# A change to a kernel

A Trainium2 kernel in raw Bass for eight cores. Each change is traced through the code before it is run; then its result is given, and at the end why.

## The inputs

The reference program's inputs, by name, type and shape, before any split over the cores:

~~~text
x: float32 [16, 512, 384]
adj: float32 [16, 512, 512]
L0_gnn_Wq: float32 [384, 384]
L0_gnn_Wk: float32 [384, 384]
L0_gnn_Wv: float32 [384, 384]
L0_gnn_bv: float32 [384]
L0_gnn_Wo: float32 [384, 384]
L0_gnn_bo: float32 [384]
L1_gnn_Wq: float32 [384, 384]
L1_gnn_bq: float32 [384]
L1_gnn_Wk: float32 [384, 384]
L1_gnn_bk: float32 [384]
L1_gnn_Wv: float32 [384, 384]
L1_gnn_bv: float32 [384]
L1_gnn_beta: float32 []
~~~

## The kernel

This version passes the check below. Parts that the changes do not touch are left out, as marked.

~~~python
from contextlib import ExitStack
from concourse import mybir
F32 = mybir.dt.float32
F32R = mybir.dt.float32r
ALU = mybir.AluOpType
ACT = mybir.ActivationFunctionType
P = 128
CORES = 8
ALL_GRAPHS = 16
B = ALL_GRAPHS // CORES
N, D, H = 512, 384, 12
HD = D // H
GH = P // HD
G = H // GH
C = N // P
HALF = N // 2
BLOCKS = 2 * G
WAVES = G * C
# ... lines 19 to 21 left out
WORK = 4
# ... lines 23 to 25 left out
DMA = 16
# ... lines 27 to 29 left out
PARTS = {"x": 1, "q": 1, "k": 2, "v": 2, "n": 1, "w": 1, "r": 1}
FREED_AFTER = {"t": 1, "x": 2, "q": 2, "k": 3, "v": 3, "n": 2, "r": 2, "w": 2}
FIRST_STEPS = [("q", 0), ("k", 0), 0, 1, 2, 3]
# ... lines 33 to 63 stand in the diff
    def __init__(self, layer, graph):
        self.layer, self.graph = layer, graph
    def before(self):
        return Unit(self.layer, self.graph - 1) if self.graph or not self.layer else Unit(0, B - 1)
LAST = Unit(1, B - 1)
class Signal:
    def __init__(self, sem, layer0=1, layer1=None):
        self.sem = sem
        self.per = (layer0, layer0 if layer1 is None else layer1)
    def at(self, unit, count):
        return unit.graph * self.per[unit.layer] + unit.layer * B * self.per[0] + count
    def begun(self, unit, count):
        return self.at(unit, count) > 0
def is_last(unit):
    return unit.layer == LAST.layer and unit.graph == LAST.graph
def place(t):
    wave = t // GH
# ... lines 81 to 87 stand in the diff
    return t - swaps_until(unit, t)
def two_layer_graph_attention(nc, x, x_turned, adj, wq0, wk0, wv0, bv0, wo0, bo0,
                              wq1, bq1, wk1, bk1, wv1, bv1, beta, out):
    with ExitStack() as ctx:
        def sb(name, shape, dt=F32):
            return ctx.enter_context(nc.sbuf_tensor(name, [P] + shape, dt))
        def signal(name, layer0=1, layer1=None):
            return Signal(ctx.enter_context(nc.semaphore(name)), layer0, layer1)
# ... lines 96 to 110 left out
        x_rows = sb("x_rows", [B, C, D])
        scratch = sb("scratch", [C, D])
        v_new = scratch
        out_rows = scratch
        spread = scratch[:].rearrange("p c d -> p (c d)").rearrange("p (g q) -> p g q", g=G)
        xT_hi = sb("xT_hi", [G, N], F32R)
        xT_lo = sb("xT_lo", [G, N], F32R)
# ... lines 118 to 128 stand in the diff
        rinv = sb("rinv", [C, H])
        oT = sb("oT", [G, N])
        stats = sb("stats", [C, 6])
        mean_var = sb("mean_var", [C, 2])
        var_eps = sb("var_eps", [C])
        rstd = sb("rstd", [C])
        ps_s = ctx.enter_context(nc.psum_tensor("ps_s", [P, GH, N], F32))
        ps_work = ctx.enter_context(nc.psum_tensor("ps_work", [P, WORK, N], F32))
# ... lines 137 to 142 left out
        w_pool_hi, w_pool_out = signal("w_pool_hi"), signal("w_pool_out")
# ... lines 144 to 147 left out
        xin_loaded = [signal(f"xin_loaded{i}") for i in range(B)]
        raw_loaded = signal("raw_loaded", 2 * DMA)
        scored = signal("scored", SLOTS_OF_UNIT)
        maxed = signal("maxed", SLOTS_OF_UNIT)
        expd = signal("expd", SLOTS_OF_UNIT)
# ... lines 153 to 159 stand in the diff
        spread_out = signal("spread_out", G, 0)
        bias_masked = signal("bias_masked", 0, C)
        bias_out = signal("bias_out", C)
        v_placed = signal("v_placed", G)
        att_hi_out, att_lo_out = signal("att_hi_out", G, 0), signal("att_lo_out", G, 0)
# ... lines 165 to 174 left out
        job_ready = {kind: signal(f"{kind}_ready", *counts) for kind, counts in per_job.items()}
        job_hi = {kind: signal(f"{kind}_hi_out", *per_job[kind]) for kind in "x"}
        job_out = {kind: signal(f"{kind}_out", *per_job[kind]) for kind in "qkvnr"}
        job_out |= {"w": summed, "x": signal("x_out", G, G)}
        def nodes(t, unit):
            return t[unit.graph].rearrange("(c p) d -> p c d", p=P)
        def features(t):
# ... lines 182 to 188 stand in the diff
        q_raw = wide(x_rows[:, 1].rearrange("p c d -> p (c d)")[:, 0:G * D])
        k_raw = wide(oT[:].rearrange("p g n -> p (g n)")[:, 0:G * D])
        one, rest, every = slice(0, P), slice(P, D), slice(0, D)
        q_scale = (float(D) ** -0.5, float(HD) ** -0.5)
# ... lines 193 to 196 left out
        def parts_of(i):
            _, m, columns, landed, factor = pieces[i]
# ... lines 199 to 205 left out
        def jobs_in(slot, own, post, nxt):
            whose_unit = {"own": own, "post": post, "next": nxt}
            return [(kind, whose_unit[whose], i, slot - start)
                    for kind, whose, i, start in SCHEDULES[own.layer, own.graph] if start <= slot < start + PARTS[kind]]
        def jobs_done(slot, own, post, nxt):
            return [(kind, unit, i) for kind, unit, i, part in jobs_in(slot, own, post, nxt)
                    if part == PARTS[kind] - 1]
# ... lines 213 to 223 stand in the diff
            taken, until, holder = {}, [0] * WORK, [None] * WORK
            def take(kind, unit, i, freed):
                seat = min(range(WORK), key=lambda n: until[n])
                taken[key(kind, unit, i)] = seat, holder[seat]
                until[seat], holder[seat] = freed, (kind, unit, i)
            for n, step in enumerate(first_steps()):
                if not isinstance(step, int):
                    take(*step, n - 100)
            slots_before = [0]
            def unit(own, post, nxt):
                for slot in range(SLOTS_OF_UNIT):
# ... lines 235 to 249 stand in the diff
        def coming(slot, own, nxt):
            unit, t = (own, slot + GH) if slot + GH < SLOTS_OF_UNIT else (nxt, slot + GH - SLOTS_OF_UNIT)
            return None if unit is None else (unit, t)
        seat_of = seats()
        def seat(kind, unit, i):
            return ps_work[:, seat_of[key(kind, unit, i)][0]]
        def seat_left(kind, unit, i):
            before = seat_of[key(kind, unit, i)][1]
            if before is None:
                return None
# ... lines 260 to 267 stand in the diff
            def load_weight(i):
                source, _, columns, landed, _ = pieces[i]
                sp.dma_start(landed[:, :, columns], features(source)[:, :, columns]).then_inc(w_loaded[i].sem, DMA)
            def load_raw_weight(i):
                if i > SECOND_PIECES:
                    sp.wait_ge(w_pool_out.sem, i - FIRST_PIECES)
                load_weight(i)
            def load_adj(unit, half):
                if bias_out.begun(unit, 2 * half):
                    sp.wait_ge(bias_out.sem, bias_out.at(unit, 2 * half))
                sp.dma_start(adj_raw, nodes(adj, unit)[:, 2 * half:2 * half + 2, :]).then_inc(raw_loaded.sem, DMA)
            def load_xin(graph):
                sp.dma_start(x_rows[:, graph], nodes(x, Unit(0, graph))).then_inc(xin_loaded[graph].sem, DMA)
            def store(unit):
# ... lines 282 to 299 stand in the diff
                if starting:
# ... lines 301 to 307 stand in the diff
                if switching:
                    sp.wait_ge(bias_out.sem, bias_out.at(own, C))
# ... lines 310 to 334 stand in the diff
            for t in range(G):
                sp.dma_start(xT_raw[:, t], x_turned[0, P * t:P * t + P]).then_inc(xT_loaded[t].sem, DMA)
            load_adj(first, 0)
            for i in (2, 3, 4):
                load_weight(i)
            sp.dma_start(bv_row[:, 0, :], bv0.partition_broadcast(P)).then_inc(setup_loaded.sem, DMA)
            sp.dma_start(bv_row[:, 1, :], bv1.partition_broadcast(P)).then_inc(setup_loaded.sem, DMA)
            sp.dma_start(bo_row[:], bo0.partition_broadcast(P)).then_inc(setup_loaded.sem, DMA)
            sp.dma_start(beta_col[:], beta.partition_broadcast(P)).then_inc(setup_loaded.sem, DMA)
            sp.dma_start(bq_col[:], bq1.rearrange("(g p) -> p g", p=P),
                         allow_slow_non_contiguous=True).then_inc(setup_loaded.sem, DMA)
            sp.dma_start(bk_col[:], bk1.rearrange("(g p) -> p g", p=P),
                         allow_slow_non_contiguous=True).then_inc(setup_loaded.sem, DMA)
# ... lines 348 to 351 left out
            sp.wait_ge(stored.sem, B * C * DMA)
        @block.gpsimd
        def _(pool):
# ... lines 355 to 381 left out
            def make_bias(unit, c):
                raw_rows, to = adj_raw[:, c % 2, :], bias[:, c, :]
                before, covered = unit.before(), GH * (WAVES - C + c + 1)
# ... lines 385 to 392 left out
            def att_lo_part(unit, g):
                pool.wait_ge(att_hi_out.sem, att_hi_out.at(unit, g + 1))
                pool.tensor_tensor(attT_lo[:, g, :], oT[:, g, :], attT_hi[:, g, :].bitcast(F32),
                                   ALU.subtract).then_inc(att_lo_out.sem, 1)
            def add_output_bias(unit):
                rows = x_rows[:, unit.graph]
                pool.wait_ge(xin_loaded[unit.graph].sem, DMA)
                pool.tensor_tensor(rows, rows, bo_row[:, None, :].to_broadcast([P, C, D]), ALU.add)\
                    .then_inc(bo_added.sem, 1)
            def add_residual(unit, chunks):
                rows = x_rows[:, unit.graph]
                for c in chunks:
                    pool.wait_ge(job_out["n"].sem, job_out["n"].at(unit, c + 1))
                    pool.tensor_tensor(rows[:, c, :], out_rows[:, c, :], rows[:, c, :], ALU.add)\
                        .then_inc(summed.sem, 1)
            def invert_deviation(unit, done, chunks):
                pool.wait_ge(var_out.sem, var_out.at(unit, done))
                pool.tensor_tensor(rstd[:, chunks], var_eps[:, chunks], pow_col[:, chunks], ALU.pow)\
                    .then_inc(rstd_out.sem, 1)
            def spread_inverse(unit, g):
                pool.wait_ge(inverted.sem, inverted.at(unit, 2 * g + 2))
                at = (slice(None), slice(None), slice(GH * g, GH * g + GH), None)
                pool.tensor_tensor(spread[:, g].rearrange("p (c h d) -> p c h d", c=C, h=GH),
                                   rinv[at].to_broadcast([P, C, GH, HD]), live_row[at].to_broadcast([P, C, GH, HD]),
# ... lines 417 to 427 stand in the diff
                switching = nxt is not None and nxt.layer != own.layer
                if post is None:
# ... lines 430 to 438 left out
                elif post.layer == 0:
                    pool.wait_ge(v_placed.sem, v_placed.at(own, G))
# ... lines 441 to 466 left out
            pool.affine_select(out=ident[:], in_=ident[:], compare_op=ALU.not_equal, fill=1.0, base=0,
                               pattern=[[-1, P]], channel_multiplier=1).then_inc(setup_pool.sem, 1)
            for c in range(2):
                make_bias(Unit(0, 0), c)
            split_weight(3)
            split_weight(4)
# ... lines 473 to 479 stand in the diff
        def _(pe):
            def products(ps, a, b, part, of):
                terms = [(s, m, t) for s, m in ((a[0], b[0]), (a[0], b[1]), (a[1], b[0])) for t in range(G)]
                size = -(-len(terms) // of)
                for k, (s, m, t) in enumerate(terms):
                    if k // size == part:
                        mm = pe.matmul(ps, s(t), m(t), start=(k == 0), stop=(k == len(terms) - 1))
                return mm
            def cols(tile, *at):
                lead, (a, b) = at[:-1], at[-1]
                return lambda t: tile[(slice(None), *lead, t, slice(a, b))]
            def first_query_product(ps_job):
# ... lines 492 to 498 left out
                for t in range(G):
                    pe.wait_ge(job_out["x"].sem, t + 1)
                    mm = pe.matmul(ps_job, w_hi[:, 0, t, 0:P], xT_lo[:, t, :], start=False, stop=(t == G - 1))
                return mm
            def job(kind, unit, i, part, ps_job):
                of = PARTS[kind]
                w, xT = (w_hi, w_lo), (xT_hi, xT_lo)
                if kind == "x":
                    if i == 0:
                        pe.wait_ge(normed.sem, normed.at(Unit(0, unit.graph), C))
                    for c in range(C):
                        mm = pe.transpose(ps_job[:, P * c:P * c + P], x_rows[:, unit.graph, c, P * i:P * i + P],
                                          ident[:])
                elif kind in "qk":
                    m = "qk".index(kind)
                    if kind == "q" and i == unit.layer == unit.graph == 0:
                        mm = first_query_product(ps_job)
                    else:
                        pe.wait_ge(job_out["x"].sem, job_out["x"].at(unit, G))
                        if unit.layer or i:
                            pe.wait_ge(w_pool_out.sem, 5 + m if unit.layer else 1 + m)
                        else:
                            pe.wait_ge(first_lo_out.sem, 1 + m)
                        mm = products(ps_job, [cols(t, m, (P * i, P * i + P)) for t in w],
                                      [cols(t, (0, N)) for t in xT], part, of)
                elif kind == "v":
                    if i == 0 and part == 0:
                        pe.wait_ge(job_out["x"].sem, job_out["x"].at(unit, G))
                        weights_split, count = (w_pool_out, 4) if unit.layer else (first_lo_out, 3)
                        pe.wait_ge(weights_split.sem, count)
                    mm = products(ps_job[:, 0:D], [cols(t, (P * i, P * i + P)) for t in xT],
# ... lines 530 to 536 stand in the diff
                    pe.wait_ge(spread_out.sem, spread_out.at(unit, i + 1))
                    for c in range(C):
                        mm = pe.transpose(ps_job[:, P * c:P * c + P], spread[:, i, P * c:P * c + P], ident[:])
                elif kind == "w":
                    if i == 0:
                        pe.wait_ge(w_pool_out.sem, 3)
                        pe.wait_ge(att_lo_out.sem, att_lo_out.at(unit, G))
                    mm = products(ps_job[:, 0:D], [cols(t, (P * i, P * i + P)) for t in (attT_hi, attT_lo)],
                                  [cols(t, (0, D)) for t in (wo_hi, wo_lo)], part, of)
                if part == of - 1:
                    mm.then_inc(job_ready[kind].sem, 1)
            def wait_for_seat(kind, unit, i):
                left = seat_left(kind, unit, i)
                if left is not None:
                    pe.wait_ge(*left)
# ... lines 552 to 555 left out
            def score(unit, wave):
                g, c = wave // C, wave % C
                if c == 0:
                    pe.wait_ge(job_out["q"].sem, job_out["q"].at(unit, g + 1))
                    pe.wait_ge(job_out["k"].sem, job_out["k"].at(unit, g + 1))
                for t in range(GH * wave, GH * wave + GH):
# ... lines 562 to 565 left out
                    pe.matmul(ps_s[:, t % GH, :], q_sb[rows, g, P * c:P * c + P], k_sb[rows, g, :], start=True,
                              stop=True, tile_position=(HD * h, 0)).then_inc(scored.sem, 1)
            def turn(unit, t):
                wait_for_seat("t", unit, t)
                pe.wait_ge(expd.sem, expd.at(unit, t + 1))
                to = seat("t", unit, t)
                for kc in range(C):
# ... lines 573 to 596 stand in the diff
                    if scoring is not None and slot % GH == 0:
# ... lines 598 to 607 stand in the diff
            for step in first_steps():
                if step == 0:
                    score(Unit(0, 0), 0)
                elif not isinstance(step, int):
# ... lines 612 to 619 stand in the diff
        def _(act):
            def split_weight(i):
                hi, _, landed, factor = parts_of(i)
                act.wait_ge(w_loaded[i].sem, DMA)
                act.activation(hi, landed, ACT.Copy, scale=factor).then_inc(first_hi_out.sem, 1)
            def job(kind, unit, i):
# ... lines 626 to 628 left out
                act.wait_ge(job_ready[kind].sem, job_ready[kind].at(unit, i + 1))
                if kind == "v":
                    if i == 0 and v_placed.begun(unit, 0):
                        act.wait_ge(v_placed.sem, v_placed.at(unit, 0))
# ... lines 633 to 642 left out
                before, to, col = unit.before(), *{"q": (q_sb, bq_col), "k": (k_sb, bk_col)}[kind]
                if scored.begun(before, GH * C * (i + 1)):
                    act.wait_ge(scored.sem, scored.at(before, GH * C * (i + 1)))
                if unit.layer:
                    done = act.activation(to[:, i, :], ps_job, ACT.Identity, bias=col[:, i:i + 1])
                else:
                    done = act.activation(to[:, i, :], ps_job, ACT.Copy)
                done.then_inc(job_out[kind].sem, 1)
            def att_hi_part(unit, own, g):
                act.wait_ge(job_ready["k"].sem, job_ready["k"].at(own, G))
                act.wait_ge(job_out["r"].sem, job_out["r"].at(unit, g + 1))
                act.activation(attT_hi[:, g, :], oT[:, g, :], ACT.Copy).then_inc(att_hi_out.sem, 1)
            def exponentials(unit, t):
                b, _, _, c, h = place(t)
                if t % (2 * GH) == 0:
                    if inverted.begun(unit, b - RING + 1):
                        act.wait_ge(inverted.sem, inverted.at(unit, b - RING + 1))
                act.wait_ge(maxed.sem, maxed.at(unit, t + 1))
                act.activation(probs[:, t // GH % HELD, t % GH, :], minus_s[:, t // GH % HELD, t % GH, :], ACT.Exp,
# ... lines 662 to 683 stand in the diff
                        for todo in jobs_done(slot - 1, own, post, nxt):
# ... lines 685 to 695 stand in the diff
                    if scoring is not None:
                        exponentials(*scoring)
            split_weight(0)
            split_weight(1)
            for t in range(G):
                act.wait_ge(xT_loaded[t].sem, DMA)
                act.activation(xT_hi[:, t, :], xT_raw[:, t, :], ACT.Copy).then_inc(xT_first_hi.sem, 1)
# ... lines 703 to 707 left out
                    job(*step)
            act.wait_ge(first_lo_out.sem, 3)
# ... lines 710 to 716 stand in the diff
                dve.sem_inc(waits_carried.sem, 1)
            def split_weight(i):
# ... lines 719 to 726 left out
            def maxima(unit, t):
                b, g, half, c, h = place(t)
                if t % GH == 0 and g == 0:
                    dve.wait_ge(bias_out.sem, bias_out.at(unit, 2 * half + c + 1))
# ... lines 731 to 735 left out
            def invert(unit, b):
                g, half = b // 2, b % 2
                at = (slice(None), slice(2 * half, 2 * half + 2), slice(GH * g, GH * g + GH))
                dve.wait_ge(expd.sem, expd.at(unit, 2 * GH * (b + 1)))
                before = unit.before()
                if b == 0 and not before.layer and before.graph >= 0:
                    dve.wait_ge(spread_out.sem, spread_out.at(before, G))
                s, m = sums[:, b % RING], minus_max[:, b % RING]
                if unit.layer:
                    dve.reciprocal(rinv[at], s).then_inc(inverted.sem, 1)
                    return
                dve.reciprocal(rinv[at], s).then_inc(inverting.sem, 1)
                dve.tensor_scalar(live_row[at], s, float(N), None, ALU.is_equal).then_inc(inverting.sem, 1)
                dve.wait_ge(inverting.sem, inverting.at(unit, 3 * b + 2))
                dve.scalar_tensor_tensor(live_row[at], m, 0.0, live_row[at], ALU.is_equal,
                                         ALU.mult).then_inc(inverting.sem, 1)
                dve.wait_ge(inverting.sem, inverting.at(unit, 3 * b + 3))
# ... lines 753 to 763 stand in the diff
                dve.wait_ge(summed.sem, summed.at(unit, c + 1))
                dve.bn_stats(stats[:, c, :], x_rows[:, unit.graph, c, :]).then_inc(stats_out.sem, 1)
            def job(kind, unit, i):
                if kind in "vqk":
                    return
                ps_job = seat(kind, unit, i)
                if kind == "x":
                    dve.wait_ge(job_hi[kind].sem, job_hi[kind].at(unit, i + 1))
                    dve.tensor_tensor(xT_lo[:, i, :], ps_job, xT_hi[:, i, :].bitcast(F32),
                                      ALU.subtract).then_inc(job_out[kind].sem, 1)
                    return
                dve.wait_ge(job_ready[kind].sem, job_ready[kind].at(unit, i + 1))
                if kind == "n":
                    if i % 2 == 0:
                        dve.wait_ge(inverted.sem, inverted.at(unit, BLOCKS - 1 + i // 2))
                    if i == 0:
                        dve.wait_ge(v_placed.sem, v_placed.at(unit, G if is_last(unit) else 2 * G))
                    dve.tensor_tensor(out_rows[:, i, :].rearrange("p (h d) -> p h d", h=H),
                                      ps_job[:, 0:D].rearrange("p (h d) -> p h d", h=H),
                                      rinv[:, i, :, None].to_broadcast([P, H, HD]),
                                      ALU.mult).then_inc(job_out["n"].sem, 1)
# ... lines 785 to 792 stand in the diff
                        dve.wait_ge(bo_added.sem, bo_added.at(unit, 1))
                    rows = x_rows[:, unit.graph, i, :]
                    dve.tensor_tensor(rows, ps_job[:, 0:D], rows, ALU.add).then_inc(summed.sem, 1)
                    row_stats(unit, i)
            def layer_norm_mean(unit, first, end):
                dve.wait_ge(stats_out.sem, stats_out.at(unit, end))
                carry_wait()
                for c in range(first, end):
                    dve.bn_aggr(mean_var[:, c, :], stats[:, c, :]).then_inc(mean_out.sem, 1)
                dve.wait_ge(mean_out.sem, mean_out.at(unit, end))
                dve.tensor_scalar(var_eps[:, first:end], mean_var[:, first:end, 1], LN_EPS, None, ALU.add)\
                    .then_inc(var_out.sem, 1)
            def layer_norm(unit, c, done=1):
                dve.wait_ge(rstd_out.sem, rstd_out.at(unit, done))
# ... lines 807 to 841 left out
            for t in range(G):
                dve.wait_ge(xT_first_hi.sem, t + 1)
                dve.tensor_tensor(xT_lo[:, t, :], xT_raw[:, t, :], xT_hi[:, t, :].bitcast(F32),
                                  ALU.subtract).then_inc(job_out["x"].sem, 1)
# ... lines 846 to 849 left out
                else:
                    job(*step)
# ... lines 852 to 865 stand in the diff
_INS = ["x", "x_turned", "adj", "L0_gnn_Wq", "L0_gnn_Wk", "L0_gnn_Wv", "L0_gnn_bv", "L0_gnn_Wo", "L0_gnn_bo",
        "L1_gnn_Wq", "L1_gnn_bq", "L1_gnn_Wk", "L1_gnn_bk", "L1_gnn_Wv", "L1_gnn_bv", "L1_gnn_beta"]
# ... lines 868 to 889 left out
~~~

## The check

Each version is built for the chip and then run in the instruction-level simulator with its race detector on. The run must end, and the outputs must be finite and agree with the reference within bounds. A version can fail by a data race, a semaphore race, a deadlock, NaN or inf, wrong values, a read of memory that it has not written, or a refusal by the build. The simulator fills memory that was never written with NaN and refuses most reads of bytes that still belong to an earlier tile. The race detector takes semaphore waits and drains, with what follows from them, as order. Queue order serves between TensorE's matmuls and transposes, except in the row-tile case below; on another engine it does not order a compute instruction's write after an earlier compute instruction's read, whatever the distance. It also counts as data races, when nothing orders them, two engines on one PSUM bank and 32-partition quadrant, reads included; two matmuls from different row tiles of one tiling mode into one bank and quadrant; and two Pool instructions in which different Q7 cores both read or both write the same 16 partitions, the cores being counted from each operand's start partition. A wait on an engine's compute instruction covers its earlier compute instructions. Most reads of SBUF or PSUM bytes last written under another tensor's name are refused, padding included.

## Change 1, to the kernel above

~~~diff
--- before.py
+++ after.py
@@ -33,31 +33,31 @@
 SCHEDULES = {
     (0, 0): [
         ("v", "own", 0, 0), ("v", "own", 1, 2), ("q", "own", 1, 4), ("v", "own", 2, 5), ("k", "own", 1, 7),
-        ("v", "own", 3, 8), ("q", "own", 2, 12), ("k", "own", 2, 15), ("q", "next", 0, 27), ("k", "next", 0, 30),
-        ("v", "next", 0, 31), ("v", "next", 1, 34), ("k", "next", 1, 40), ("q", "next", 1, 42),
-        ("v", "next", 2, 45), ("v", "next", 3, 45)],
+        ("v", "own", 3, 8), ("q", "own", 2, 13), ("k", "own", 2, 17), ("q", "next", 0, 25), ("k", "next", 0, 28),
+        ("v", "next", 0, 32), ("v", "next", 1, 35), ("v", "next", 2, 38), ("q", "next", 1, 40),
+        ("v", "next", 3, 42), ("k", "next", 1, 45)],
     (0, 1): [
-        ("r", "post", 0, 7), ("q", "own", 2, 8), ("r", "post", 1, 9), ("k", "own", 2, 10),
-        ("r", "post", 2, 11), ("w", "post", 0, 16), ("w", "post", 1, 16), ("w", "post", 2, 17),
-        ("w", "post", 3, 18), ("x", "next", 0, 27), ("x", "next", 1, 28), ("x", "next", 2, 29),
-        ("q", "next", 0, 32), ("k", "next", 0, 33), ("v", "next", 0, 35), ("v", "next", 1, 37),
-        ("v", "next", 2, 41), ("v", "next", 3, 41), ("q", "next", 1, 43), ("k", "next", 1, 45)],
+        ("q", "own", 2, 5), ("r", "post", 0, 9), ("r", "post", 1, 10), ("k", "own", 2, 11), ("r", "post", 2, 13),
+        ("w", "post", 0, 18), ("w", "post", 1, 20), ("w", "post", 2, 21),
+        ("w", "post", 3, 22), ("x", "next", 0, 31), ("x", "next", 1, 32), ("x", "next", 2, 33),
+        ("q", "next", 0, 34), ("k", "next", 0, 36), ("v", "next", 0, 38), ("v", "next", 1, 40),
+        ("v", "next", 2, 41), ("v", "next", 3, 43), ("q", "next", 1, 45), ("k", "next", 1, 46)],
     (1, 0): [
-        ("r", "post", 0, 7), ("r", "post", 1, 8), ("q", "own", 2, 9), ("k", "own", 2, 9), ("r", "post", 2, 12),
-        ("w", "post", 0, 16), ("w", "post", 1, 17), ("w", "post", 2, 18), ("w", "post", 3, 19),
-        ("x", "next", 0, 27), ("x", "next", 1, 28), ("x", "next", 2, 29), ("q", "next", 0, 32),
-        ("k", "next", 0, 32), ("v", "next", 0, 35), ("v", "next", 1, 36), ("v", "next", 2, 39),
-        ("q", "next", 1, 39), ("v", "next", 3, 42), ("k", "next", 1, 45)],
+        ("q", "own", 2, 5), ("r", "post", 0, 9), ("r", "post", 1, 10), ("k", "own", 2, 11), ("r", "post", 2, 13),
+        ("w", "post", 0, 18), ("w", "post", 1, 20), ("w", "post", 2, 21), ("w", "post", 3, 22),
+        ("x", "next", 0, 31), ("x", "next", 1, 32), ("x", "next", 2, 33), ("q", "next", 0, 34),
+        ("k", "next", 0, 36), ("v", "next", 0, 38), ("v", "next", 1, 40), ("v", "next", 2, 41),
+        ("v", "next", 3, 43), ("q", "next", 1, 45), ("k", "next", 1, 46)],
     (1, 1): [
-        ("n", "post", 0, 7), ("n", "post", 1, 8), ("n", "post", 2, 9), ("n", "post", 3, 11),
-        ("q", "own", 2, 14), ("k", "own", 2, 16), ("n", "own", 0, 46), ("n", "own", 1, 46)],
+        ("q", "own", 2, 5), ("k", "own", 2, 9), ("n", "post", 0, 14), ("n", "post", 1, 16), ("n", "post", 2, 18),
+        ("n", "post", 3, 20)],
 }
-SPLIT_ATTENDED = (12, 13, 14)
+SPLIT_ATTENDED = (14, 15, 16)
 BIAS_SLOTS = (36, 40, 44, 47)
-NORM_SLOT = (21, 14)
-NORMED_SLOT = (23, 24)
-WEIGH_AT = (5, 5, 5, 5)
-O_COPY_AT = 7
+NORM_SLOT = (25, 23)
+NORMED_SLOT = (27, 32)
+WEIGH_AT = (8, 10)
+O_COPY_AT = 12
 HEADS = ((2, 3, 0, 1), (0, 1, 2, 3))
 SWAPPED = 2
 class Unit:
@@ -81,7 +81,15 @@
     block, c = wave // 2, wave % 2
     return block, block // 2, block % 2, c, HEADS[c][t % GH]
 def swapped_on_dve(unit, t):
-    return t % GH < SWAPPED and not (is_last(unit) and t // (2 * GH) == BLOCKS - 1)
+    return t % GH < SWAPPED and moves(unit, t // (GH * C))
+def moves(unit, g):
+    return not (is_last(unit) and g == G - 1)
+def nth_group(unit, g):
+    return G * (B * unit.layer + unit.graph) + g
+def chunk_of(h, half, swapped):
+    return 2 * half + ((h < SWAPPED) if swapped else (h >= SWAPPED))
+def row_of(h, half):
+    return GH * half + (h + SWAPPED) % GH
 def swaps_until(unit, t):
     return sum(swapped_on_dve(unit, n) for n in range(t))
 def turns_until(unit, t):
@@ -118,11 +126,14 @@
         attT_hi, attT_lo = xT_hi, xT_lo
         q_sb = sb("q_sb", [G, N])
         k_sb = sb("k_sb", [G, N])
-        v_sb = sb("v_sb", [G, C, P])
+        v_sb = sb("v_sb", [G + 1, C, P])
         minus_s = sb("minus_s", [HELD, GH, N])
         probs = minus_s
-        probsT = sb("probsT", [2, C, 2, GH, C, HD])
-        swapped = sb("swapped", [2, C, 2 * SWAPPED, C, HD])
+        turned_probs = sb("turned_probs", [2, C, GH, 2, P])
+        moved_probs = sb("moved_probs", [C, 2 * GH, C, HD])
+        late_probs = moved_probs[:].rearrange("p a r c q -> p (a r c q)")\
+            .rearrange("p (c h e q) -> p c h e q", c=C, h=GH, e=2)
+        swapped = sb("swapped", [2, C, 2 * GH, C, HD])
         minus_max = sb("minus_max", [RING, 2, GH])
         sums = sb("sums", [RING, 2, GH])
         live_row = sb("live_row", [C, H])
@@ -153,7 +164,7 @@
         turned = signal("turned", SLOTS_OF_UNIT // 2)
         turned_out = signal("turned_out", SLOTS_OF_UNIT // 2)
         swap_out = signal("swap_out", SLOTS_OF_UNIT // 2)
-        moved = [signal(f"moved{i}", G * C * C * DMA) for i in range(2)]
+        moved = [signal(f"moved{i}") for i in range(2)]
         o_ready, o_out = signal("o_ready", BLOCKS), signal("o_out", BLOCKS)
         inverting = signal("inverting", 3 * BLOCKS, 0)
         inverted = signal("inverted", BLOCKS)
@@ -182,7 +193,7 @@
             return t.rearrange("(t p) n -> p t n", p=P)
         def wide(tile):
             return tile.rearrange("p (t n) -> p t n", t=G)
-        first_raw = probsT[:].rearrange("p b a e h c q -> p (b a e h c q)")
+        first_raw = turned_probs[:].rearrange("p b c h e q -> p (b c h e q)")
         xT_raw = wide(first_raw[:, 0:G * N])
         v_raw = wide(first_raw[:, G * N:G * N + G * D])
         xT_next_raw = wide(scratch[:].rearrange("p c d -> p (c d)"))
@@ -213,11 +224,11 @@
         def first_steps():
             return [step if step in range(GH) else (step[0], Unit(0, 0), step[1]) for step in FIRST_STEPS]
         def last_jobs():
-            return [("n", LAST, i) for i in range(C // 2, C)]
-        def weighed_at(slot, own, post):
-            if slot > 2 * GH:
-                return own, slot // (2 * GH) - 1
-            return None if post is None else (post, BLOCKS - 1)
+            return [("n", LAST, i) for i in range(C)]
+        def weighed_at(slot, own, post, at):
+            if slot >= GH * C:
+                return (own, slot // (GH * C) - 1) if slot % (GH * C) == at else None
+            return (post, G - 1) if post is not None and slot == at else None
         def key(kind, unit, i):
             return kind, unit.layer, unit.graph, i
         def seats():
@@ -235,15 +246,15 @@
                     now = slots_before[0] + slot
                     if not swapped_on_dve(own, slot):
                         take("t", own, slot, now + FREED_AFTER["t"])
-                    weighed = weighed_at(slot, own, post)
-                    if slot % (2 * GH) == WEIGH_AT[0] and weighed is not None:
+                    weighed = weighed_at(slot, own, post, WEIGH_AT[0])
+                    if weighed is not None:
                         take("o", *weighed, now - WEIGH_AT[0] + O_COPY_AT + 0.9)
                     for kind, its_unit, i, part in jobs_in(slot, own, post, nxt):
                         if part == 0:
                             take(kind, its_unit, i, now + FREED_AFTER[kind])
                 slots_before[0] += SLOTS_OF_UNIT
             units(unit)
-            take("o", LAST, BLOCKS - 1, slots_before[0] + 1)
+            take("o", LAST, G - 1, slots_before[0] + 1)
             for n, (kind, its_unit, i) in enumerate(last_jobs()):
                 take(kind, its_unit, i, slots_before[0] + 2 + n)
             return taken
@@ -260,8 +271,9 @@
             kind, unit, i = before
             if kind == "t":
                 return turned_out.sem, turned_out.at(unit, turns_until(unit, i + 1))
-            done = o_out if kind == "o" else job_out[kind]
-            return done.sem, done.at(unit, i + 1)
+            if kind == "o":
+                return o_out.sem, o_out.at(unit, 2 * (i + 1))
+            return job_out[kind].sem, job_out[kind].at(unit, i + 1)
         block = ctx.enter_context(nc.Block())
         @block.sync
         def _(sp):
@@ -282,18 +294,18 @@
                 for c in range(C):
                     sp.wait_ge(normed.sem, normed.at(unit, c + 1))
                     sp.dma_start(out[unit.graph, P * c:P * c + P], x_rows[:, unit.graph, c]).then_inc(stored.sem, DMA)
-            def move_block(unit, b):
-                if is_last(unit) and b == BLOCKS - 1:
+            def move_group(unit, g):
+                if not moves(unit, g):
                     return
-                sp.wait_ge(swap_out.sem, swap_out.at(unit, swaps_until(unit, 2 * GH * (b + 1))))
-                if o_ready.begun(unit, b - 1):
-                    sp.wait_ge(o_ready.sem, o_ready.at(unit, b - 1))
-                to = probsT[:, b % 2].rearrange("p a e h c q -> p a (e h c q)")
+                parity = nth_group(unit, g) % 2
+                sp.wait_ge(swap_out.sem, swap_out.at(unit, 2 * GH * (g + 1)))
+                if o_ready.begun(unit, 2 * g):
+                    sp.wait_ge(o_ready.sem, o_ready.at(unit, 2 * g))
                 for a in range(C):
                     for kq in range(C):
-                        sp.dma_start(to[HD * kq:HD * kq + HD, a, SWAPPED * P:3 * SWAPPED * P],
-                                     swapped[HD * a:HD * a + HD, b % 2, kq].rearrange("p h c q -> p (h c q)"))\
-                            .then_inc(moved[b % 2].sem, DMA)
+                        sp.dma_start(moved_probs[HD * kq:HD * kq + HD, a].rearrange("p r c q -> p (r c q)"),
+                                     swapped[HD * a:HD * a + HD, parity, kq].rearrange("p r c q -> p (r c q)"))\
+                            .then_inc(moved[parity].sem, DMA)
             def unit(own, post, nxt):
                 starting = post is None
                 switching = nxt is not None and nxt.layer != own.layer
@@ -301,7 +313,6 @@
                     sp.wait_ge(w_pool_out.sem, 1)
                     sp.wait_ge(first_lo_out.sem, 1)
                     load_weight(5)
-                move_block(own, 0)
                 if starting:
                     sp.wait_ge(v_placed.sem, v_placed.at(own, G))
                     sp.dma_start(xT_next_raw, features(x_turned[1])).then_inc(xT_next_loaded.sem, DMA)
@@ -310,25 +321,23 @@
                     load_raw_weight(6)
                 elif nxt is not None:
                     load_adj(nxt, 0)
-                move_block(own, 1)
+                if not starting:
+                    move_group(post, G - 1)
+                move_group(own, 0)
                 if starting:
                     sp.wait_ge(w_pool_out.sem, 3)
                     load_xin(1)
                 if switching:
                     load_raw_weight(7)
-                move_block(own, 2)
-                if switching:
                     load_raw_weight(8)
-                move_block(own, 3)
+                move_group(own, 1)
                 if post is not None and post.layer:
                     store(post)
-                if switching:
-                    sp.wait_ge(w_pool_out.sem, 6)
-                    load_adj(nxt, 0)
-                move_block(own, 4)
                 if nxt is not None:
+                    if switching:
+                        sp.wait_ge(w_pool_out.sem, 6)
+                        load_adj(nxt, 0)
                     load_adj(nxt, 1)
-                move_block(own, 5)
             first = Unit(0, 0)
             load_weight(0)
             load_weight(1)
@@ -417,11 +426,11 @@
                                    ALU.mult).then_inc(spread_out.sem, 1)
             def place_values(unit, g):
                 pool.wait_ge(job_out["v"].sem, job_out["v"].at(unit, C))
-                before = unit.before()
-                if o_ready.begun(before, 2 * g + 2):
-                    pool.wait_ge(o_ready.sem, o_ready.at(before, 2 * g + 2))
+                n = nth_group(unit, g)
+                if n > G:
+                    pool.wait_ge(o_ready.sem, 2 * (n - G))
                 cols = slice(P * g, P * g + P)
-                pool.tensor_tensor(v_sb[:, g], v_new[:, :, cols],
+                pool.tensor_tensor(v_sb[:, n % (G + 1)], v_new[:, :, cols],
                                    bv_row[:, unit.layer, None, cols].to_broadcast([P, C, P]),
                                    ALU.add).then_inc(v_placed.sem, 1)
             def unit(own, post, nxt):
@@ -473,7 +482,6 @@
             pool.wait_ge(setup_loaded.sem, 6 * DMA)
             pool.tensor_scalar(bq_col[:], bq_col[:], q_scale[1], None, ALU.mult).then_inc(setup_scaled.sem, 1)
             units(unit)
-            add_residual(LAST, range(C // 2))
             invert_deviation(LAST, 1, slice(0, C // 2))
             invert_deviation(LAST, 2, slice(C // 2, C))
         @block.tensor
@@ -530,7 +538,7 @@
                                   [cols(t, 2, (0, D)) for t in w], part, of)
                 elif kind == "n":
                     if i % 2 == 0:
-                        pe.wait_ge(o_out.sem, o_out.at(unit, BLOCKS - 1 + i // 2))
+                        pe.wait_ge(o_out.sem, o_out.at(unit, BLOCKS - 1 + i // 2 if is_last(unit) else BLOCKS))
                     for g in range(G):
                         mm = pe.transpose(ps_job[:, P * g:P * g + P], oT[:, g, P * i:P * i + P], ident[:])
                 elif kind == "r":
@@ -573,24 +581,40 @@
                     mm = pe.transpose(to[:, P * kc:P * kc + P], probs[:, t // GH % HELD, t % GH, P * kc:P * kc + P],
                                       ident[:])
                 mm.then_inc(turned.sem, 1)
-            def weigh_values(unit, b, kc):
-                g, half = b // 2, b % 2
-                if half == 0 and kc == 0:
+            def value(g, kc, h):
+                return v_sb[:, g % (G + 1), kc, HD * h:HD * h + HD]
+            def sum_at(unit, g, h):
+                return seat("o", unit, g)[HD * h:HD * h + HD].rearrange("p (e c q) -> p e c q", e=2, c=2)
+            def weigh_turned(unit, g):
+                pe.wait_ge(v_placed.sem, v_placed.at(unit, g + 1))
+                pe.wait_ge(turned_out.sem, turned_out.at(unit, turns_until(unit, GH * C * (g + 1))))
+                wait_for_seat("o", unit, g)
+                for kc in range(C):
+                    for h in range(GH):
+                        mm = pe.matmul(sum_at(unit, g, h)[:, :, chunk_of(h, 0, False)], value(nth_group(unit, g), kc, h),
+                                       turned_probs[:, nth_group(unit, g) % 2, kc, h], start=(kc == 0),
+                                       stop=(kc == C - 1))
+                mm.then_inc(o_ready.sem, 1)
+            def weigh_moved(unit, g):
+                n = nth_group(unit, g)
+                pe.wait_ge(moved[n % 2].sem, C * C * DMA * (n // 2 + 1))
+                for kc in range(C):
+                    for h in range(GH):
+                        of = moved_probs[:].rearrange("p a (e r) c q -> p e r c a q", e=2)
+                        mm = pe.matmul(sum_at(unit, g, h)[:, :, chunk_of(h, 0, True)], value(nth_group(unit, g), kc, h),
+                                       of[:, :, row_of(h, 0), kc], start=(kc == 0), stop=(kc == C - 1))
+                mm.then_inc(o_ready.sem, 1)
+            def weigh_late(unit, g, half):
+                if half == 0:
                     pe.wait_ge(v_placed.sem, v_placed.at(unit, g + 1))
-                if kc == 0:
-                    end = 2 * GH * (b + 1)
-                    pe.wait_ge(turned_out.sem, turned_out.at(unit, turns_until(unit, end)))
-                    if not (is_last(unit) and b == BLOCKS - 1):
-                        pe.wait_ge(moved[b % 2].sem, moved[b % 2].at(unit, C * C * DMA * (b // 2 + 1)))
-                    wait_for_seat("o", unit, b)
-                to = seat("o", unit, b)
-                for h in range(GH):
-                    mm = pe.matmul(to[HD * h:HD * h + HD, HALF * half:HALF * half + HALF],
-                                   v_sb[:, g, kc, HD * h:HD * h + HD],
-                                   probsT[:, b % 2, :, :, h, kc, :].rearrange("p a e q -> p e a q"),
-                                   start=(kc == 0), stop=(kc == C - 1))
-                if kc == C - 1:
-                    mm.then_inc(o_ready.sem, 1)
+                    wait_for_seat("o", unit, g)
+                pe.wait_ge(turned_out.sem, turned_out.at(unit, turns_until(unit, GH * C * g + 2 * GH * (half + 1))))
+                for of, swapped_set in ((turned_probs[:, nth_group(unit, g) % 2], False), (late_probs, True)):
+                    for kc in range(C):
+                        for h in range(GH):
+                            mm = pe.matmul(sum_at(unit, g, h)[:, half, chunk_of(h, 0, swapped_set)], value(nth_group(unit, g), kc, h),
+                                           of[:, kc, h, half], start=(kc == 0), stop=(kc == C - 1))
+                mm.then_inc(o_ready.sem, 1)
             def unit(own, post, nxt):
                 for slot in range(SLOTS_OF_UNIT):
                     scoring = coming(slot, own, nxt)
@@ -598,10 +622,10 @@
                         score(scoring[0], scoring[1] // GH)
                     if not swapped_on_dve(own, slot):
                         turn(own, slot)
-                    weighed = weighed_at(slot, own, post)
-                    if weighed is not None:
-                        for kc in [kc for kc, at in enumerate(WEIGH_AT) if at == slot % (2 * GH)]:
-                            weigh_values(*weighed, kc)
+                    for weigh, at in zip((weigh_turned, weigh_moved), WEIGH_AT):
+                        weighed = weighed_at(slot, own, post, at)
+                        if weighed is not None:
+                            weigh(*weighed)
                     for todo in jobs_in(slot, own, post, nxt):
                         side_job(*todo)
             pe.wait_ge(setup_pool.sem, 6)
@@ -612,8 +636,8 @@
                     for part in range(PARTS[step[0]]):
                         side_job(*step, part)
             units(unit)
-            for kc in range(C):
-                weigh_values(LAST, BLOCKS - 1, kc)
+            for half in range(2):
+                weigh_late(LAST, G - 1, half)
             for todo in last_jobs():
                 side_job(*todo, 0)
         @block.scalar
@@ -662,22 +686,26 @@
                                bias=minus_max[:, b % RING, c, h:h + 1], scale=-1.0,
                                accum_out=sums[:, b % RING, c, h:h + 1]).then_inc(expd.sem, 1)
             def turned_copy(unit, t):
-                b, _, _, c, h = place(t)
-                if o_ready.begun(unit, b - 1):
-                    act.wait_ge(o_ready.sem, o_ready.at(unit, b - 1))
+                b, g, half, c, h = place(t)
+                late = t % GH < SWAPPED
+                if late and o_ready.begun(unit, 2 * g):
+                    act.wait_ge(o_ready.sem, o_ready.at(unit, 2 * g))
+                elif o_ready.begun(unit, 2 * g - 3):
+                    act.wait_ge(o_ready.sem, o_ready.at(unit, 2 * g - 3))
                 act.wait_ge(turned.sem, turned.at(unit, turns_until(unit, t + 1)))
-                act.activation(probsT[:, b % 2, :, c, h], seat("t", unit, t).rearrange("p (c a q) -> p a c q", c=C, a=C),
+                to = late_probs if late else turned_probs[:, nth_group(unit, g) % 2]
+                act.activation(to[:, :, h, half], seat("t", unit, t).rearrange("p (c q) -> p c q", c=C),
                                ACT.Copy).then_inc(turned_out.sem, 1)
-            def o_copy(unit, b):
-                g, half = b // 2, b % 2
+            def o_copy(unit, g, halves=slice(0, 2)):
                 before = unit.before()
-                act.wait_ge(o_ready.sem, o_ready.at(unit, b + 1))
+                act.wait_ge(o_ready.sem, o_ready.at(unit, 2 * g + halves.stop))
                 if before.layer and g == 0:
-                    act.wait_ge(job_ready["n"].sem, job_ready["n"].at(before, 2 * half + 2))
-                elif not before.layer and half == 0 and att_lo_out.begun(before, g + 1):
+                    act.wait_ge(job_ready["n"].sem, job_ready["n"].at(before, C))
+                elif not before.layer and att_lo_out.begun(before, g + 1):
                     act.wait_ge(att_lo_out.sem, att_lo_out.at(before, g + 1))
-                cols = slice(HALF * half, HALF * half + HALF)
-                act.activation(oT[:, g, cols], seat("o", unit, b)[:, cols], ACT.Copy).then_inc(o_out.sem, 1)
+                cols = slice(HALF * halves.start, HALF * halves.stop)
+                act.activation(oT[:, g, cols], seat("o", unit, g)[:, cols], ACT.Copy)\
+                    .then_inc(o_out.sem, halves.stop - halves.start)
             def unit(own, post, nxt):
                 for slot in range(SLOTS_OF_UNIT):
                     if slot:
@@ -685,11 +713,9 @@
                             job(*todo)
                     if post is not None and post.layer == 0 and slot in SPLIT_ATTENDED:
                         att_hi_part(post, own, SPLIT_ATTENDED.index(slot))
-                    if slot % (2 * GH) == O_COPY_AT:
-                        if slot > 2 * GH:
-                            o_copy(own, slot // (2 * GH) - 1)
-                        elif post is not None:
-                            o_copy(post, BLOCKS - 1)
+                    weighed = weighed_at(slot, own, post, O_COPY_AT)
+                    if weighed is not None:
+                        o_copy(*weighed)
                     if not swapped_on_dve(own, slot):
                         turned_copy(own, slot)
                     scoring = coming(slot, own, nxt)
@@ -710,7 +736,8 @@
             act.wait_ge(w_pool_out.sem, 2)
             act.wait_ge(setup_scaled.sem, 1)
             units(unit)
-            o_copy(LAST, BLOCKS - 1)
+            for half in range(2):
+                o_copy(LAST, G - 1, slice(half, half + 1))
         @block.vector
         def _(dve):
             def carry_wait():
@@ -753,11 +780,12 @@
                 dve.tensor_scalar(live_row[at], live_row[at], -1.0, 1.0, ALU.mult, ALU.add)\
                     .then_inc(inverted.sem, 1)
             def swap(unit, t):
-                b, _, _, c, _ = place(t)
-                if t % (2 * GH) == 0 and moved[b % 2].begun(unit, C * C * DMA * (b // 2)):
-                    dve.wait_ge(moved[b % 2].sem, moved[b % 2].at(unit, C * C * DMA * (b // 2)))
+                _, g, half, c, h = place(t)
+                n = nth_group(unit, g)
+                if t % (C * GH) == 0 and n >= 2:
+                    dve.wait_ge(moved[n % 2].sem, C * C * DMA * (n // 2))
                 dve.wait_ge(expd.sem, expd.at(unit, t + 1))
-                dve.transpose(swapped[:, b % 2, :, SWAPPED * c + t % GH].rearrange("p k c q -> p c k q"),
+                dve.transpose(swapped[:, n % 2, :, row_of(h, half)].rearrange("p k c q -> p c k q"),
                               probs[:, t // GH % HELD, t % GH, :].rearrange("p (c k q) -> p c k q", c=C, k=C))\
                     .then_inc(swap_out.sem, 1)
             def row_stats(unit, c):
@@ -785,8 +813,7 @@
                     if i and not is_last(unit):
                         row_stats(unit, i - 1)
                 elif kind == "r":
-                    if i == G - 1:
-                        dve.wait_ge(o_out.sem, o_out.at(unit, BLOCKS))
+                    dve.wait_ge(o_out.sem, o_out.at(unit, 2 * (i + 1)))
                     dve.tensor_tensor(oT[:, i, :], ps_job, oT[:, i, :], ALU.mult).then_inc(job_out["r"].sem, 1)
                 elif kind == "w":
                     if i == 0:
@@ -852,14 +879,12 @@
             units(unit)
             invert(LAST, BLOCKS - 1)
             half = C // 2
-            for c in range(half):
-                row_stats(LAST, c)
-            layer_norm_mean(LAST, 0, half)
-            for c, todo in enumerate(last_jobs(), start=half):
+            for c, todo in enumerate(last_jobs()):
                 job(*todo)
                 add_last_residual(c)
-            for c in range(half, C):
                 row_stats(LAST, c)
+                if c == half - 1:
+                    layer_norm_mean(LAST, 0, half)
             layer_norm_mean(LAST, half, C)
             for c in range(C):
                 layer_norm(LAST, c, done=1 + c // half)
~~~

### Trace

1. Hunks in order.
- SCHEDULES and slot constants: side jobs re-timed, WEIGH_AT = (8, 10), O_COPY_AT = 12.
- Helpers: `moves`, `nth_group`, `chunk_of`, `row_of`; the last unit's whole group 2 is no longer swapped on DVE.
- Buffers: `v_sb` gets G+1 slots; `turned_probs`, `moved_probs` (aliased as `late_probs`) and a larger `swapped` replace `probsT`.
- Signals: `moved[i]` has no per-unit count. `first_raw` lies over `turned_probs`.
- Seats: one "o" PSUM seat per group; `o_out` counts 2 per group.
- SP: `move_group` replaces `move_block`. Pool: `place_values` rotates over 4 slots.
- PE: `weigh_turned`, `weigh_moved`, `weigh_late`.
- ACT: `turned_copy` picks its target; `o_copy` works by group.
- DVE: `swap` addresses by row; the r wait and the tail change.

2. Numbers: G=3, C=4, GH=4, BLOCKS=6, SLOTS_OF_UNIT=48. A group is 16 slots. Groups are n=0..11, and n=11 is (LAST, 2).

3. Do the head and chunk maps agree? HEADS[0]=(2,3,0,1) and HEADS[1]=(0,1,2,3). Swapped slots have t%4<2: heads 2,3 at c=0 and 0,1 at c=1. `chunk_of(h, 0, True)` gives 1 for h<2 and 0 otherwise, while the unswapped form gives the reverse. Both match `place`.

4. Is the moved layout right? `swap` puts query block A's transposed data in `swapped[32A+q', parity, k, row, c, p']`. The DMA puts it in `moved_probs[32k+q', A, row, c, p']`, so the partition is the key within chunk c. `row_of(h, half)` = 4*half + (h+2)%4, and `(e r)` reads e=half, r=row_of(h,0), giving an AP [P,2,4,32] of 256 elements. The output is [32,2,128], also 256. The layout is consistent.

5. Does the accumulation survive two sets in one bank? `weigh_turned` finishes kc=0..3 for its columns before `weigh_moved` starts. A later `start` clears bits over the bank × quadrant but leaves data, as the PSUM page of the Trainium skill states. The heads h write different quadrants. The finished columns stay intact.

6. Normal reuse of the buffers. `moved_probs` is single; `move_group` waits `o_ready.at(unit, 2 * g)`, which is `weigh_moved` of the preceding group. `swapped[n%2]` is guarded by `moved[n % 2]` ≥ 256*(n//2): for n=2 that is 256, group 0's sixteen DMAs. Group n+2's moves wait for its swaps, and those waited for group n's moves, so increments do not mix. `turned_probs` parity waits 2g-3 = 2(g-2)+1, the `weigh_turned` two groups back. `v_sb`: n=3 uses slot 3, never used before; n=4 takes slot 0 after `o_ready` ≥ 2, group 0 done. All of these are covered.

7. Startup alias: `first_raw` needs 1536+1152=2688 elements of 8192. ACT waits `first_lo_out` ≥ 3 before `units(unit)`, as before. Who reads `v_raw` is in lines left out.

8. Space: `v_sb` grows 2 KiB, `moved_probs` adds 16 KiB, `swapped` goes from 16 to 32 KiB; about 34 KiB more in all. HELD and several tiles are left out, so the total cannot be formed.

9. `o_copy` increments by `halves.stop - halves.start` = 2. The Trainium skill's overview says compute semaphores increment by 1, and whether the builder enforces that on ACT is not shown. The counts agree: 2 per group, 6 per unit.

10. When can the late copies start? In unit (1,1), g=2, t=32: `moves` is false, so slot 32 is turned, and `late = t % GH < SWAPPED` is true. ACT then runs `act.wait_ge(o_ready.sem, o_ready.at(unit, 2 * g))`. With per-unit 6, `at(LAST, 4)` = 6 + 12 + 4 = 22.

11. Which instruction makes `o_ready` 22? Two increments per group; groups 0..10 give 22, the last being `weigh_moved(LAST, 1)`. On PE it runs when `weighed_at(slot, ..., 10)` gives (own, 1). `slot // 16 - 1` = 1 and `slot % 16 == 10` mean slot 42. `weigh_turned(LAST, 1)` at slot 40 makes only 21.

12. Can PE reach slot 42 while ACT waits at slot 32? ACT's order within a slot is jobs, `o_copy`, `turned_copy(own, slot)`, then `exponentials(*scoring)`. Scoring at slot s is t=s+4. ACT has finished slot 31, hence exponentials through t=35, so `expd` stands at 36 within this unit. It is stopped in slot 32 before exponential 36.

13. PE at slot 36 executes `turn(own, 36)`, since the whole group is turned: `pe.wait_ge(expd.sem, expd.at(unit, t + 1))` asks for 37. That needs ACT's slot 32 to end. PE may stop sooner on a seat waiting for `turned_out`, but it cannot pass slot 36. `weigh_moved(LAST, 1)` is six slots behind that.

14. Could another increment stand in for the 22nd? `o_ready` is incremented only by `weigh_turned`, `weigh_moved` and `weigh_late`. The late ones come after `units(unit)` on PE. `Signal.begun(unit, 4)` is true, so the wait is really emitted. ACT and PE waits are in program order on their own streams. The cycle is: ACT slot 32 → `weigh_moved` at PE slot 42 → PE `turn(36)` → ACT `exponentials(36)` → ACT slot 32.

15. Do earlier units meet the same cycle? There t%4<2 slots are swapped on DVE, so `late` is never true; turned copies at g=2 wait only for 2g-3=1, issued at PE slot 24. For g=0 the wait is the previous unit's third count, long past. SP's wait before `move_group(own, 0)` is for `weigh_moved(post, 2)` at PE slot 10, and `move_group(post, G - 1)` stands ahead of it. These units do not stall here.

16. The tail. `weigh_late(LAST, 2, 1)` writes the same "o" seat right after half 0. ACT's `o_copy` of half 0 waits only for `o_ready.at(unit, 5)` and then reads all quadrants of that bank. The turned copies half 1 waits for precede `o_copy` on ACT and do not order it, so PE writes and ACT reads one bank and quadrants unordered. That would be a PSUM conflict, yet it lies behind the deadlock.

17. Weighing: the cycle of steps 10 to 14 is certain on every schedule and stands before the tail, so it is met before the bank conflict. Build refusal through space or the increment of 2 stays open but unshown. The forecast is a deadlock in the last unit.

Verdict before the run: it deadlocks (chance of passing: 3 in 100).

### Result

The version deadlocked.

~~~text
DeadlockException: Deadlock detected!
simulate(): machine quiescent with 12 timeline(s) still parked — deadlock:
  Core 0: PE waits for ACT, ACT waits for PE.
  Core 0: PE is stuck at I-1616 (EventSemaphore, just before kernel.py:581): k_out (Sem162) is 7 and must be >= 8. ACT I-3149 (Activation, kernel.py:671) would add 1, but comes 18 instructions after I-3119, where ACT is stuck; 2 more instructions would add to it.
  Core 0: ACT is stuck at I-3119 (Activation, kernel.py:697): turned (Sem129) is 50 and must be >= 51. PE I-1620 (Matmult, kernel.py:581) would add 1, but comes 4 instructions after I-1616, where PE is stuck; 53 more instructions would add to it.
  Core 0: DVE is stuck at I-4130 (EventSemaphore, just before kernel.py:760): scored (Sem126) is 108 and must be >= 109. PE I-1628 (Matmult, kernel.py:574) would add 1, but comes 10 instructions after I-1616, where PE is stuck; 83 more instructions would add to it.
  Core 0: PL is stuck at I-442 (TensorTensor, kernel.py:404): att_hi_out (Sem142) is 3 and must be >= 4. ACT
~~~

## Trying a fix

PE waits before `turn` of slot 6 in unit (1,0) for `k_out` 8, the seat's last holder; ACT waits for `turned` 51 from that turn. Layer 0 gives `k_out` 6, and k 0 makes 7. The change starts k "next" 1 at slot 46 with two parts, so it ends in 47. ACT copies `jobs_done(slot - 1, ...)` only for slots 1 to 47, so it never copies a job ending in 47. Hence only three additions remain instead of five. Both entries at 46 need slot 45, which still copies in 47. The ring of trace steps 10 to 14 and the bank conflict of step 16 stand behind. Late copies need free memory: `swapped[:, 1]`, after group 9's moves. The second late half must wait for the first `o_copy`.

~~~diff
--- before.py
+++ after.py
@@ -42,5 +42,5 @@
         ("w", "post", 3, 22), ("x", "next", 0, 31), ("x", "next", 1, 32), ("x", "next", 2, 33),
         ("q", "next", 0, 34), ("k", "next", 0, 36), ("v", "next", 0, 38), ("v", "next", 1, 40),
-        ("v", "next", 2, 41), ("v", "next", 3, 43), ("q", "next", 1, 45), ("k", "next", 1, 46)],
+        ("v", "next", 2, 41), ("v", "next", 3, 43), ("q", "next", 1, 45), ("k", "next", 1, 45)],
     (1, 0): [
         ("q", "own", 2, 5), ("r", "post", 0, 9), ("r", "post", 1, 10), ("k", "own", 2, 11), ("r", "post", 2, 13),
@@ -48,5 +48,5 @@
         ("x", "next", 0, 31), ("x", "next", 1, 32), ("x", "next", 2, 33), ("q", "next", 0, 34),
         ("k", "next", 0, 36), ("v", "next", 0, 38), ("v", "next", 1, 40), ("v", "next", 2, 41),
-        ("v", "next", 3, 43), ("q", "next", 1, 45), ("k", "next", 1, 46)],
+        ("v", "next", 3, 43), ("q", "next", 1, 45), ("k", "next", 1, 45)],
     (1, 1): [
         ("q", "own", 2, 5), ("k", "own", 2, 9), ("n", "post", 0, 14), ("n", "post", 1, 16), ("n", "post", 2, 18),
@@ -132,7 +132,7 @@
         turned_probs = sb("turned_probs", [2, C, GH, 2, P])
         moved_probs = sb("moved_probs", [C, 2 * GH, C, HD])
-        late_probs = moved_probs[:].rearrange("p a r c q -> p (a r c q)")\
+        swapped = sb("swapped", [2, C, 2 * GH, C, HD])
+        late_probs = swapped[:, nth_group(LAST, G - 1) % 2].rearrange("p a r c q -> p (a r c q)")\
             .rearrange("p (c h e q) -> p c h e q", c=C, h=GH, e=2)
-        swapped = sb("swapped", [2, C, 2 * GH, C, HD])
         minus_max = sb("minus_max", [RING, 2, GH])
         sums = sb("sums", [RING, 2, GH])
@@ -609,4 +609,6 @@
                     pe.wait_ge(v_placed.sem, v_placed.at(unit, g + 1))
                     wait_for_seat("o", unit, g)
+                else:
+                    pe.wait_ge(o_out.sem, o_out.at(unit, 2 * g + 1))
                 pe.wait_ge(turned_out.sem, turned_out.at(unit, turns_until(unit, GH * C * g + 2 * GH * (half + 1))))
                 for of, swapped_set in ((turned_probs[:, nth_group(unit, g) % 2], False), (late_probs, True)):
@@ -689,6 +691,7 @@
                 b, g, half, c, h = place(t)
                 late = t % GH < SWAPPED
-                if late and o_ready.begun(unit, 2 * g):
-                    act.wait_ge(o_ready.sem, o_ready.at(unit, 2 * g))
+                if late:
+                    n = nth_group(unit, g)
+                    act.wait_ge(moved[n % 2].sem, C * C * DMA * (n // 2))
                 elif o_ready.begun(unit, 2 * g - 3):
                     act.wait_ge(o_ready.sem, o_ready.at(unit, 2 * g - 3))
~~~

Both k products now end in slot 46, so ACT copies them in 47 and no count is lost; seats free by the plan are taken at 45. Group 11 is never swapped, so `swapped[:, 1]` is free once `moved[1]` reaches 1280, and no space is added. The late halves alternate with their copies without a ring. The risk is the last unit's tail, never reached so far, with `add_last_residual` and other lines left out. Chance of passing: 77 in 100.

The patched version failed with a data race.

~~~text
RaceCondition: Single-core race (core 0)
READ(rinv) without proper synchronization with prior op WRITE(rinv) which is DVE instruction #513, but this READ is only synchronized with DVE instructions through #512.
Prior Instruction I-4417 : DVE Reciprocal wait:S[expd]>=152 out=[dt.float32@rinv_set:[[48, 128], [12, 2], [1, 4]]] in=[dt.float32@sums_set:[[24, 128], [1, 8]]]  update:S[inverted]++1
Current Instruction I-4437 : DVE TensorTensor wait:S[v_placed]>=12 out=[dt.float32@scratch_set:[[1536, 128], [1, 384]]] in=[dt.float32@ps_work_set:[[2048, 128], [1, 384]], dt.float32@rinv_set:[[48, 128], [1, 12], [0, 32]]] op=AluOpType.mult  update:S[n_out]++1
~~~

### A second try, on top of the first

The first try's cause held: the `k_out` stall is gone and a hidden race shows. I-4417 waits for `expd` 152, which is 144 + 8, so it is `invert(LAST, 0)`. I-4437 multiplies into `scratch` after `v_placed` 12; 20 ids later, that is the "n" job 0 of post (1,0), since 6 + 2 * 3 = 12. Both use the single `rinv`, so a wait alone would only order a read of the wrong unit's reciprocals. The change moved the post jobs from slots 7 to 11 to slots 14 to 20, because `o_copy` of post's group 2 now comes at 12. The slot of `invert` is left out, so the jobs cannot safely be moved back before it. LAST therefore needs its own reciprocals. For (1,0), post is layer 0 and `invert` waits for `spread_out`.

~~~diff
--- before.py
+++ after.py
@@ -139,4 +139,5 @@
         live_row = sb("live_row", [C, H])
         rinv = sb("rinv", [C, H])
+        rinv_last = sb("rinv_last", [C, H])
         oT = sb("oT", [G, N])
         stats = sb("stats", [C, 6])
@@ -773,5 +774,6 @@
                 s, m = sums[:, b % RING], minus_max[:, b % RING]
                 if unit.layer:
-                    dve.reciprocal(rinv[at], s).then_inc(inverted.sem, 1)
+                    inverse = rinv_last if is_last(unit) else rinv
+                    dve.reciprocal(inverse[at], s).then_inc(inverted.sem, 1)
                     return
                 dve.reciprocal(rinv[at], s).then_inc(inverting.sem, 1)
@@ -812,5 +814,5 @@
                     dve.tensor_tensor(out_rows[:, i, :].rearrange("p (h d) -> p h d", h=H),
                                       ps_job[:, 0:D].rearrange("p (h d) -> p h d", h=H),
-                                      rinv[:, i, :, None].to_broadcast([P, H, HD]),
+                                      (rinv_last if is_last(unit) else rinv)[:, i, :, None].to_broadcast([P, H, HD]),
                                       ALU.mult).then_inc(job_out["n"].sem, 1)
                     if i and not is_last(unit):
~~~

Unit (1,0) keeps `rinv` untouched through all four post jobs, while LAST writes and reads `rinv_last`, ordered by the existing `inverted` waits for 5 and 6 within the unit. The cost is 48 floats a partition and no count changes. What remains is the last unit after this point: the late weighing, the four tail jobs, and a left-out `add_last_residual` that now serves chunks 0 and 1 too. Chance of passing: 76 in 100.

The patched version passed the check.

The run confirms the patch as a whole; it was not run on a chip. It cures both faults: every k copy is issued, and LAST has its own reciprocals. `late_probs` on `swapped[:, 1]` and the second late half's wait for `o_out` were not run alone; their need rests on the code, as in steps 10 to 14 and step 16. The count of 12 does not by itself name the unit in the race, since the wait of LAST is also for 6 + 3 + 3 = 12. The place does: the "n" jobs of LAST come after `units(unit)`, not 20 ids after `invert(LAST, 0)`. "LAST therefore needs its own reciprocals" is too strict, since ordering `invert(LAST, 0)` after the last "n" job of post would also keep the values; whether the schedule allows that rests on left-out lines. The schedule (1, 0) was mended too; no other such place shows.

## Why change 1 failed

The rule comes from the printed loops: a job's start plus its parts minus one must be at most 46, because ACT looks at `slot - 1` and nothing after its loop collects slot 47. The earlier kernel was protected by starting k at 45. A chip would hang too: ACT never issues the instruction that writes `k_sb` group 1 and adds this count, and the next one that would add it stands behind the wait.

The second rule is about a single buffer that two units use. The last read of any bytes by one unit must be ordered before the first write of the same bytes by the next, or the units need separate storage. `rinv` is written for block 0 of LAST while the jobs of its post unit still have to read it. The earlier kernel placed those jobs sooner, likely before `invert`, whose slot stands in left-out lines. Waits on counts of the post unit, such as `inverted`, prove that its values were once written, not that they are still there.

The trace in hindsight. The outcome was right by a wrong cause. Steps 10 to 14 decided it, with a cycle in the last unit. Recounted, that cycle holds (22 needed, `weigh_moved(LAST, 1)` at slot 42, `turn(36)` needs 37), but it was not reached: the stall comes one unit earlier.

Step 15, "These units do not stall here", is misleading as an all-clear, since Unit(1, 0) stalls at slot 6. Step 17, "is met before the bank conflict", holds in order, but its forecast, "a deadlock in the last unit", is false.

Step 1 passed over the schedules as "re-timed". No step tested their last slots, and step 6, on reuse, did not look at `rinv`, which raced in LAST once the first stall was gone. The bank conflict of step 16 also stands in the code, not run: the patched version removes it and the cycle together, before either could show. Steps 8 and 9 left space and the increment of 2 open; the build got past both. Step 7 rested on left-out lines.

To carry over. When a slot schedule is re-timed, add each job's part count to its start and check that the consumer loop still visits that job's completion slot, above all where the loop looks at `slot - 1` and skips slot 0. Then check that each delayed read is still ordered before the next unit overwrites its buffer.
